# A change to a kernel

A Trainium2 kernel in Tile for eight cores. Each change is traced through the code before it is run; then its result is given, and at the end why.

## The inputs

From the reference program:

~~~python
kernel_name = 'mk_adj_resnorm_d1_adj_r2_e8f7cf'
~~~

The reference program's inputs, by name, type and shape, before any split over the cores:

~~~text
x: bfloat16 [32, 256, 384]
adj: bfloat16 [32, 256, 256]
L0_gnn_wq: bfloat16 [384, 384]
L0_gnn_bq: bfloat16 [384]
L0_gnn_wk: bfloat16 [384, 384]
L0_gnn_bk: bfloat16 [384]
L0_gnn_wv: bfloat16 [384, 384]
L0_gnn_bv: bfloat16 [384]
L0_gnn_wo: bfloat16 [384, 384]
L0_gnn_bo: bfloat16 [384]
L0_gnn_w1: bfloat16 [384, 1536]
L0_gnn_b1: bfloat16 [1536]
L0_gnn_w2: bfloat16 [1536, 384]
L0_gnn_b2: bfloat16 [384]
L0_gnn_alpha1: bfloat16 [384]
L0_gnn_gamma1: bfloat16 [384]
L0_gnn_alpha2: bfloat16 [384]
L0_gnn_gamma2: bfloat16 [384]
~~~

## The kernel

This version passes the check below.

~~~python
import concourse.bass as bass
from concourse import mybir
from concourse.libnrt import PhysicalAddress, get_fabric, logical_to_physical_core_id
BF = mybir.dt.bfloat16
F32 = mybir.dt.float32
ACT = mybir.ActivationFunctionType
ALU = mybir.AluOpType
NB, T, D, H, DH, F = 4, 256, 384, 8, 48, 1536
TOK = NB * T
SCALE = DH ** -0.5
def input_shard_spec():
    c = ("core_a", "core_b", "hbm")
    return {"x": (c, None, None), "adj": (c, None, None)}
def kernel(tc, ins, outs):
    nc = tc.nc
    out = outs[0]
    g = {k[7:]: v for k, v in ins.items() if k.startswith("L0_gnn_")}
    x, adj = ins["x"], ins["adj"]
    xf = x[:, :, :].rearrange("b t d -> (b t) d")
    with (
        tc.sbuf_pool(name="const", bufs=1) as cp,
        tc.sbuf_pool(name="work", bufs=2) as wp,
        tc.psum_pool(name="psA", bufs=2) as psA,
        tc.psum_pool(name="psB", bufs=2) as psB,
        tc.psum_pool(name="psT", bufs=2) as psT,
    ):
        xt = cp.tile([128, 8, D], BF, name="xt")
        wqk = wp.tile([128, 2, 3, D], BF, name="wqk", tag="pT")
        wq, wk = wqk[:, 0], wqk[:, 1]
        wv = cp.tile([128, 3, D], BF, name="wv")
        wo = cp.tile([128, 3, D], BF, name="wo")
        w1 = cp.tile([128, 3, F], BF, name="w1")
        w2 = cp.tile([128, 12, D], BF, name="w2")
        ad = wp.tile([128, NB, 2, T], BF, name="ad", tag="pT")
        R = cp.tile([32, 128], BF, name="R")
        ident = cp.tile([128, 128], BF, name="ident")
        ones = cp.tile([128, 128], BF, name="ones")
        wqp = cp.tile([128, 3, H, 64], BF, name="wqp")
        wkp = cp.tile([128, 3, H, 64], BF, name="wkp")
        va = cp.tile([128, 8, H, 50], BF, name="va")
        mhalf = cp.tile([128, 2], F32, name="mhalf")
        kw = {k: g[k][:, :].rearrange("(c p) f -> p c f", p=128) for k in ("wq", "wk", "wv", "wo", "w1", "w2")}
        xk = xf.rearrange("(n p) d -> p n d", p=128)
        nc.gpsimd.memset(ones[:], 1.0)
        nc.vector.memset(R[:], 0.0)
        nc.scalar.dma_start(out=wq, in_=kw["wq"])
        nc.sync.dma_start(out=xt[:, 0:4], in_=xk[:, 0:4])
        nc.scalar.dma_start(out=wk, in_=kw["wk"])
        nc.gpsimd.affine_select(out=ident[:], in_=ones[:], compare_op=ALU.is_equal, fill=0.0,
                                base=0, pattern=[[-1, 128]], channel_multiplier=1)
        for i, v_ in enumerate(("bq", "bk")):
            nc.gpsimd.dma_start(out=R[4 * i:4 * i + 4, :].rearrange("q (j e) -> q j e", j=2)[:, :, 0:DH],
                                in_=g[v_][:].rearrange("(q j d) -> q j d", q=4, j=2))
        for (v_, a, n) in (("bv", 8, 3), ("gamma1", 11, 3), ("b1", 14, 12)):
            nc.gpsimd.dma_start(out=R[a:a + n, :], in_=g[v_][:].rearrange("(n p) -> n p", p=128))
        nc.sync.dma_start(out=wv[:], in_=kw["wv"])
        nc.sync.dma_start(out=ad[:], in_=adj[:, :, :].rearrange("b (n p) k -> p b n k", p=128))
        nc.sync.dma_start(out=xt[:, 4:8], in_=xk[:, 4:8])
        nc.sync.dma_start(out=wo[:], in_=kw["wo"])
        rows = {}
        def load_row(v_):
            t_ = cp.tile([128, D], BF, name="r_" + v_)
            nc.sync.dma_start(out=t_[:], in_=g[v_][:].unsqueeze(0).broadcast_to([128, D]))
            rows[v_] = t_
        for v_ in ("bo", "alpha1", "gamma1", "b2"):
            load_row(v_)
        nc.sync.dma_start(out=w1[:], in_=kw["w1"])
        for v_ in ("alpha2", "gamma2"):
            load_row(v_)
        nc.sync.dma_start(out=w2[:], in_=kw["w2"])
        nc.vector.memset(wqp[:, :, :, DH:64], 0.0)
        nc.vector.memset(wkp[:, :, :, DH:64], 0.0)
        nc.vector.memset(va[:, :, :, DH:DH + 1], 1.0)
        nc.vector.memset(mhalf[:], -0.5)
        nc.vector.tensor_copy(wqp[:, :, :, 0:DH], wq.rearrange("p c (h e) -> p c h e", h=H))
        nc.vector.tensor_copy(wkp[:, :, :, 0:DH], wk.rearrange("p c (h e) -> p c h e", h=H))
        ptr = psT.tile([128, 32], BF, name="tp")
        nc.tensor.transpose(ptr[:], R[:], ident[0:32, 0:32])
        cols = cp.tile([128, 32], F32, name="cols")
        nc.vector.tensor_copy(cols[:], ptr[:])
        colb = cp.tile([128, 32], BF, name="colb")
        nc.vector.tensor_copy(colb[:], ptr[:])
        bqs = cp.tile([128, 4], F32, name="bqs")
        nc.vector.tensor_scalar(bqs[:], cols[:, 0:4], SCALE, None, ALU.mult)
        bvb = cp.tile([128, 3, 128], BF, name="bvb")
        nc.vector.tensor_copy(bvb[:], colb[:, 8:11].unsqueeze(2).broadcast_to([128, 3, 128]))
        qT = wp.tile([128, 4, TOK], BF, name="qT", tag="hT")
        kT = wp.tile([128, 4, TOK], BF, name="kT", tag="hT")
        ea = [cp.tile([128, 2, T], BF, name=f"ea{b}") for b in range(NB)]
        sums = cp.tile([128, 8, H], F32, name="sums")
        xT = [cp.tile([128, 3, 512], BF, name=f"xT{i}") for i in range(2)]
        x1T = [cp.tile([128, 3, 512], BF, name=f"x1T{i}") for i in range(2)]
        x1b = [cp.tile([128, D], BF, name=f"x1b{i}") for i in range(8)]
        xb = [cp.tile([128, D], BF, name=f"xb{i}") for i in range(8)]
        xg = [cp.tile([128, D], BF, name=f"xg{i}") for i in range(8)]
        every = cp.tile([128, 64, D], BF, name="every")
        mine = cp.tile([128, 8, D], BF, name="mine")
        rbo = cp.tile([128, D], BF, name="rbo")
        g1b = cp.tile([128, D], BF, name="g1b")
        def rstd(ssq, n, scale, eps):
            v_ = wp.tile([128, n], F32, name="rv")
            nc.gpsimd.tensor_scalar(v_[:], ssq, scale, eps, ALU.mult, ALU.add)
            r_ = wp.tile([128, n], F32, name="rr")
            nc.gpsimd.tensor_tensor(r_[:], v_[:], mhalf[:, 0:n], ALU.pow)
            return r_
        def x_transpose(n):
            pt = psT.tile([128, 3, 128], BF, name="tp")
            for c in range(3):
                nc.tensor.transpose(pt[:, c, :], xt[:, n, c * 128:(c + 1) * 128], ident[:])
            dst = xT[n // 4][:, :, (n % 4) * 128:(n % 4 + 1) * 128]
            if n % 2:
                nc.scalar.copy(dst, pt[:])
            else:
                nc.vector.tensor_copy(dst, pt[:])
        def adj_transpose(b):
            pa = psT.tile([128, 2, 2, 128], BF, name="tp")
            for kt in range(2):
                for qt in range(2):
                    nc.tensor.transpose(pa[:, kt, qt, :], ad[:, b, qt, kt * 128:(kt + 1) * 128], ident[:])
            nc.scalar.activation(ea[b][:], pa[:].rearrange("p k n t -> p k (n t)"), ACT.Exp)
        def qk(hf, pr):
            ts = slice(hf * 512, (hf + 1) * 512)
            ps = psA.tile([128, 2, 512], F32, name="s")
            for i, w_ in enumerate((wqp, wkp)):
                for c in range(3):
                    nc.tensor.matmul(ps[:, i, :], w_[:, c, 2 * pr:2 * pr + 2, :].rearrange("p h e -> p (h e)"),
                                     xT[hf][:, c, :], start=(c == 0), stop=(c == 2))
            nc.scalar.activation(qT[:, pr, ts], ps[:, 0, :], ACT.Identity, bias=bqs[:, pr:pr + 1], scale=SCALE)
            nc.vector.tensor_scalar(kT[:, pr, ts], ps[:, 1, :], cols[:, 4 + pr:5 + pr], None, ALU.add)
        def vproj(n):
            ps = psB.tile([128, D], F32, name="mm")
            for c in range(3):
                nc.tensor.matmul(ps[:], xT[n // 4][:, c, (n % 4) * 128:(n % 4 + 1) * 128], wv[:, c, :],
                                 start=(c == 0), stop=(c == 2))
            nc.vector.tensor_copy(va[:, n, :, 0:DH], ps[:].rearrange("p (h e) -> p h e", h=H))
        pTs = {}
        def scores(b, pr):
            if pr == 0:
                pTs[b] = wp.tile([128, H, 2, T], BF, name="pT", tag="pT")
            ps = psA.tile([128, 2, 512], F32, name="s")
            for kt in range(2):
                for j in range(2):
                    nc.tensor.matmul(ps[:, j, kt * 256:(kt + 1) * 256],
                                     kT[64 * j:64 * j + 64, pr, b * T + kt * 128: b * T + kt * 128 + 128],
                                     qT[64 * j:64 * j + 64, pr, b * T:(b + 1) * T], start=True, stop=True)
            e_ = wp.tile([128, 2, 512], BF, name="e_")
            nc.scalar.activation(e_[:], ps[:], ACT.Exp)
            nc.vector.tensor_tensor(pTs[b][:, 2 * pr:2 * pr + 2].rearrange("p j k t -> p j (k t)"), e_[:],
                                    ea[b][:].rearrange("p k t -> p (k t)").unsqueeze(1).broadcast_to([128, 2, 512]),
                                    ALU.mult)
        ctxs, xns = {}, {}
        def pv(n):
            b, qt = n // 2, n % 2
            pc = psB.tile([128, H, 49], F32, name="mm")
            for h in range(H):
                for kt in range(2):
                    nc.tensor.matmul(pc[:, h, :], pTs[b][:, h, kt, qt * 128:(qt + 1) * 128],
                                     va[:, 2 * b + kt, h, 0:49], start=(kt == 0), stop=(kt == 1))
            nc.vector.tensor_copy(sums[:, n, :], pc[:, :, 48])
            rs = wp.tile([128, H], F32, name="rs")
            nc.vector.reciprocal(rs[:], sums[:, n, :])
            ctxs[n] = wp.tile([128, H, DH], BF, name="ctx")
            nc.vector.tensor_tensor(ctxs[n][:], pc[:, :, 0:DH], rs[:].unsqueeze(2).broadcast_to([128, H, DH]), ALU.mult)
        def ctx_transpose(n):
            pt = psT.tile([128, 3, 128], BF, name="tp")
            c2 = ctxs[n][:].rearrange("p h e -> p (h e)")
            for c in range(3):
                nc.tensor.transpose(pt[:, c, :], c2[:, c * 128:(c + 1) * 128], ident[:])
            ctxs[n] = wp.tile([128, 3, 128], BF, name="ctxT")
            nc.scalar.copy(ctxs[n][:], pt[:])
        def wo_norm(n):
            po = psB.tile([128, D], F32, name="mm")
            for c in range(3):
                nc.tensor.matmul(po[:], ctxs[n][:, c, :], wo[:, c, :], start=(c == 0), stop=(c == 2))
            y = wp.tile([128, D], F32, name="y")
            nc.vector.tensor_tensor(y[:], po[:], xb[n][:], ALU.add)
            sq = wp.tile([128, D], BF, name="sq")
            ssq = wp.tile([128, 1], F32, name="ssq")
            nc.scalar.activation(sq[:], y[:], ACT.Square, accum_out=ssq[:])
            r_ = rstd(ssq[:], 1, 1.0 / D, 1e-6)
            xns[n] = wp.tile([128, D], BF, name="xn")
            nc.vector.scalar_tensor_tensor(xns[n][:], y[:], r_[:], rows["alpha1"][:], ALU.mult, ALU.mult)
            nc.gpsimd.tensor_tensor(x1b[n][:], xns[n][:], g1b[:], ALU.add)
        def x1_transpose(n):
            pt = psT.tile([128, 3, 128], BF, name="tp")
            for c in range(3):
                nc.tensor.transpose(pt[:, c, :], xns[n][:, c * 128:(c + 1) * 128], ident[:])
            nc.vector.tensor_tensor(x1T[n // 4][:, :, (n % 4) * 128:(n % 4 + 1) * 128], pt[:],
                                    cols[:, 11:14].unsqueeze(2).broadcast_to([128, 3, 128]), ALU.add)
        hTs = {}
        def ff1(hf, m2):
            if m2 == 0:
                hTs[hf] = wp.tile([128, 12, 512], BF, name="hT", tag="hT")
            ps = psA.tile([128, 2, 512], F32, name="s")
            for j in range(2):
                m = 2 * m2 + j
                for c in range(3):
                    nc.tensor.matmul(ps[:, j, :], w1[:, c, m * 128:(m + 1) * 128], x1T[hf][:, c, :],
                                     start=(c == 0), stop=(c == 2))
                nc.scalar.activation(hTs[hf][:, m, :], ps[:, j, :], ACT.Silu, bias=cols[:, 14 + m:15 + m])
        def residual_g(n):
            nc.gpsimd.tensor_tensor(xg[n][:], xt[:, n], rows["gamma2"][:], ALU.add)
        def ff2(n):
            hf, i = n // 4, n % 4
            pz = psB.tile([128, D], F32, name="mm")
            for m in range(12):
                nc.tensor.matmul(pz[:], hTs[hf][:, m, i * 128:(i + 1) * 128], w2[:, m, :], start=(m == 0), stop=(m == 11))
            y2 = wp.tile([128, D], F32, name="y2")
            nc.vector.tensor_tensor(y2[:], pz[:], x1b[n][:], ALU.add)
            sq = wp.tile([128, D], BF, name="sq")
            ssq = wp.tile([128, 1], F32, name="ssq")
            nc.scalar.activation(sq[:], y2[:], ACT.Square, accum_out=ssq[:])
            r_ = rstd(ssq[:], 1, 1.0 / D, 1e-6)
            v1 = wp.tile([128, D], F32, name="v1")
            nc.vector.tensor_tensor(v1[:], y2[:], rows["alpha2"][:], ALU.mult)
            v = wp.tile([128, D], F32, name="v")
            nc.vector.scalar_tensor_tensor(v[:], v1[:], r_[:], xg[n][:], ALU.mult, ALU.add)
            st = wp.tile([128, 6], F32, name="st")
            nc.vector.bn_stats(st[:], v[:])
            mv = wp.tile([128, 2], F32, name="mv")
            nc.vector.bn_aggr(mv[:], st[:])
            r2 = rstd(mv[:, 1:2], 1, 1.0, 1e-5)
            nc.vector.tensor_scalar(mine[:, n, :], v[:], mv[:, 0:1], r2[:], ALU.subtract, ALU.mult)
        def row_const():
            pr_ = psB.tile([128, D], F32, name="mm")
            for c in range(3):
                nc.tensor.matmul(pr_[:], bvb[:, c, :], wo[:, c, :], start=(c == 0), stop=(c == 2))
            nc.vector.tensor_tensor(rbo[:], pr_[:], rows["bo"][:], ALU.add)
            nc.gpsimd.tensor_tensor(g1b[:], rows["gamma1"][:], rows["b2"][:], ALU.add)
        def residual_b(n):
            nc.gpsimd.tensor_tensor(xb[n][:], xt[:, n], rbo[:], ALU.add)
        steps = """
        XT0 XT1 XT2 XT3 QK00 AT0 QK01 S00 QK02 S01 AT1 QK03 S02 VP0 S03 VP1 S10 VP2 S11 VP3 S12 AT2 AT3 S13
        RC RB0 RB1 XT4 XT5 PV0 XT6 PV1 XT7 QK10 CT0 CT1 RB2 RB3 QK11 WO0 S20 WO1 QK12 PV2 S21 PV3 XN0 QK13 XN1
        RB4 RB5 S22 CT2 CT3 VP4 S23 WO2 VP5 WO3 S30 VP6 VP7 S31 RB6 RB7 XN2 S32 XN3 PV4 S33 PV5
        FA00 CT4 CT5 FA01 WO4 WO5 PV6 FA02 PV7 RG0 RG1 XN4 FA03 XN5 CT6 CT7 FA04 WO6 FA05 WO7 RG2 RG3 FB0 XN6 FB1
        XN7 RG4 RG5 FB2 FB3 RG6 RG7 FA10 FA11 FA12 FA13 FA14 FA15 FB4 FB5 FB6 FB7
        """.split()
        call = dict(XT=x_transpose, AT=adj_transpose, QK=qk, S=scores, VP=vproj, PV=pv, CT=ctx_transpose, WO=wo_norm,
                    XN=x1_transpose, FA=ff1, FB=ff2, RC=row_const, RB=residual_b, RG=residual_g)
        for st_ in steps:
            k = st_.rstrip("0123456789")
            call[k](*(int(c) for c in st_[len(k):]))
        pieces = ((0, 4), (4, 6), (6, 7), (7, 8))
        ov = out[:, :, :].rearrange("(r b) (t p) d -> r p (b t) d", b=NB, p=128)
        fabric = get_fabric()
        with tc.collective(replica_groups=[list(range(8))], shared_outs=[every[:]], sems=len(pieces)) as cc:
            for gi, (lo, hi) in enumerate(pieces):
                slot = lambda r: every[:, lo * 8 + r * (hi - lo): lo * 8 + (r + 1) * (hi - lo), :]
                for arm in tc.SwitchCoreId([mybir.EngineType.Pool, mybir.EngineType.SP]):
                    rank = arm.logical % 8
                    first = arm.logical - rank
                    def address(r):
                        return PhysicalAddress.from_phys(logical_to_physical_core_id(first + r, arm.node_id_4),
                                                         node_id=arm.node_id_4)
                    def mask(r):
                        me, to = address(r), address(0)
                        return fabric.reachable_engines(me.rid, int(me.se_id), to.rid, int(to.se_id))
                    if rank:
                        to = address(0)
                        cc.remote_dma(slot(rank), mine[:, lo:hi, :], remote_sem=cc.sems[gi], pid=to.pnc,
                                      routing_id=to.rid, dma_engine_mask=mask(rank))
                    else:
                        nc.sync.dma_start(out=ov[0, :, lo:hi], in_=mine[:, lo:hi, :])
                        cc.wait_entry_barrier(synchronizes=[every[:]])
                        cc.wait_inc(cc.sems[gi], sum(bin(mask(r)).count("1") for r in range(1, 8)), acquire=[every[:]])
                        for r in range(1, 8):
                            nc.sync.dma_start(out=ov[r, :, lo:hi], in_=slot(r))
~~~

## The check

Each version is built for the chip and then run in the instruction-level simulator with its race detector on. The run must end, and the outputs must be finite and agree with the reference within bounds. A version can fail by a data race, a semaphore race, a deadlock, NaN or inf, wrong values, a read of memory that it has not written, or a refusal by the build. The simulator fills memory that was never written with NaN and refuses most reads of bytes that still belong to an earlier tile. Tile gives a tile its slot at its first write; tiles of one tag take their slots in the order in which the code first writes them, while other ready work may be reordered; a deadlock over slots is found when the kernel is built. The race detector takes semaphore waits and drains, with what follows from them, as order. Queue order serves between TensorE's matmuls and transposes, except in the row-tile case below; on another engine it does not order a compute instruction's write after an earlier compute instruction's read, whatever the distance. It also counts as data races, when nothing orders them, two engines on one PSUM bank and 32-partition quadrant, reads included; two matmuls from different row tiles of one tiling mode into one bank and quadrant; and two Pool instructions in which different Q7 cores both read or both write the same 16 partitions, the cores being counted from each operand's start partition. A wait on an engine's compute instruction covers its earlier compute instructions. Most reads of SBUF or PSUM bytes last written under another tensor's name are refused, padding included.

## Change 1, to the kernel above

~~~diff
--- before.py
+++ after.py
@@ -32,7 +32,10 @@
         w1 = cp.tile([128, 3, F], BF, name="w1")
         w2 = cp.tile([128, 12, D], BF, name="w2")
         ad = wp.tile([128, NB, 2, T], BF, name="ad", tag="pT")
-        R = cp.tile([32, 128], BF, name="R")
+        R = cp.tile([8, 128], BF, name="R")
+        R2 = cp.tile([18, 128], BF, name="R2")
+        warm = cp.tile([128, 512], BF, name="warm")
+        eps = cp.tile([128, 2], F32, name="eps")
         ident = cp.tile([128, 128], BF, name="ident")
         ones = cp.tile([128, 128], BF, name="ones")
         wqp = cp.tile([128, 3, H, 64], BF, name="wqp")
@@ -41,21 +44,23 @@
         mhalf = cp.tile([128, 2], F32, name="mhalf")
         kw = {k: g[k][:, :].rearrange("(c p) f -> p c f", p=128) for k in ("wq", "wk", "wv", "wo", "w1", "w2")}
         xk = xf.rearrange("(n p) d -> p n d", p=128)
+        nc.vector.memset(warm[:], 0.0)
+        nc.vector.memset(R[:], 0.0)
         nc.gpsimd.memset(ones[:], 1.0)
-        nc.vector.memset(R[:], 0.0)
+        nc.sync.dma_start(out=xt[:, 0:4], in_=xk[:, 0:4])
         nc.scalar.dma_start(out=wq, in_=kw["wq"])
-        nc.sync.dma_start(out=xt[:, 0:4], in_=xk[:, 0:4])
-        nc.scalar.dma_start(out=wk, in_=kw["wk"])
+        nc.sync.dma_start(out=wk, in_=kw["wk"])
         nc.gpsimd.affine_select(out=ident[:], in_=ones[:], compare_op=ALU.is_equal, fill=0.0,
                                 base=0, pattern=[[-1, 128]], channel_multiplier=1)
         for i, v_ in enumerate(("bq", "bk")):
-            nc.gpsimd.dma_start(out=R[4 * i:4 * i + 4, :].rearrange("q (j e) -> q j e", j=2)[:, :, 0:DH],
+            nc.scalar.dma_start(out=R[4 * i:4 * i + 4, :].rearrange("q (j e) -> q j e", j=2)[:, :, 0:DH],
                                 in_=g[v_][:].rearrange("(q j d) -> q j d", q=4, j=2))
         for (v_, a, n) in (("bv", 8, 3), ("gamma1", 11, 3), ("b1", 14, 12)):
-            nc.gpsimd.dma_start(out=R[a:a + n, :], in_=g[v_][:].rearrange("(n p) -> n p", p=128))
+            nc.gpsimd.dma_start(out=R2[a - 8:a - 8 + n, :], in_=g[v_][:].rearrange("(n p) -> n p", p=128))
         nc.sync.dma_start(out=wv[:], in_=kw["wv"])
-        nc.sync.dma_start(out=ad[:], in_=adj[:, :, :].rearrange("b (n p) k -> p b n k", p=128))
+        nc.sync.dma_start(out=ad[:, 0:2], in_=adj[0:2, :, :].rearrange("b (n p) k -> p b n k", p=128))
         nc.sync.dma_start(out=xt[:, 4:8], in_=xk[:, 4:8])
+        nc.sync.dma_start(out=ad[:, 2:4], in_=adj[2:4, :, :].rearrange("b (n p) k -> p b n k", p=128))
         nc.sync.dma_start(out=wo[:], in_=kw["wo"])
         rows = {}
         def load_row(v_):
@@ -72,18 +77,28 @@
         nc.vector.memset(wkp[:, :, :, DH:64], 0.0)
         nc.vector.memset(va[:, :, :, DH:DH + 1], 1.0)
         nc.vector.memset(mhalf[:], -0.5)
+        nc.vector.memset(eps[:, 0:1], 1e-6)
+        nc.vector.memset(eps[:, 1:2], 1e-5)
         nc.vector.tensor_copy(wqp[:, :, :, 0:DH], wq.rearrange("p c (h e) -> p c h e", h=H))
         nc.vector.tensor_copy(wkp[:, :, :, 0:DH], wk.rearrange("p c (h e) -> p c h e", h=H))
-        ptr = psT.tile([128, 32], BF, name="tp")
-        nc.tensor.transpose(ptr[:], R[:], ident[0:32, 0:32])
-        cols = cp.tile([128, 32], F32, name="cols")
-        nc.vector.tensor_copy(cols[:], ptr[:])
-        colb = cp.tile([128, 32], BF, name="colb")
-        nc.vector.tensor_copy(colb[:], ptr[:])
+        cols = cp.tile([128, 8], F32, name="cols")
+        cols2 = cp.tile([128, 18], F32, name="cols2")
         bqs = cp.tile([128, 4], F32, name="bqs")
-        nc.vector.tensor_scalar(bqs[:], cols[:, 0:4], SCALE, None, ALU.mult)
         bvb = cp.tile([128, 3, 128], BF, name="bvb")
-        nc.vector.tensor_copy(bvb[:], colb[:, 8:11].unsqueeze(2).broadcast_to([128, 3, 128]))
+        def warm_up(k):
+            pw = psA.tile([128, 2, 512], F32, name="s")
+            for i in range(k):
+                nc.tensor.matmul(pw[:, i % 2, :], warm[:, 0:128], warm[:], start=True, stop=True)
+        def columns1():
+            ptr = psT.tile([128, 8], BF, name="tp")
+            nc.tensor.transpose(ptr[:], R[:], ident[0:8, 0:8])
+            nc.vector.tensor_copy(cols[:], ptr[:])
+            nc.vector.tensor_scalar(bqs[:], cols[:, 0:4], SCALE, None, ALU.mult)
+        def columns2():
+            ptr = psT.tile([128, 18], BF, name="tp")
+            nc.tensor.transpose(ptr[:], R2[:], ident[0:18, 0:18])
+            nc.vector.tensor_copy(cols2[:], ptr[:])
+            nc.vector.tensor_copy(bvb[:], ptr[:, 0:3].unsqueeze(2).broadcast_to([128, 3, 128]))
         qT = wp.tile([128, 4, TOK], BF, name="qT", tag="hT")
         kT = wp.tile([128, 4, TOK], BF, name="kT", tag="hT")
         ea = [cp.tile([128, 2, T], BF, name=f"ea{b}") for b in range(NB)]
@@ -93,7 +108,7 @@
         x1b = [cp.tile([128, D], BF, name=f"x1b{i}") for i in range(8)]
         xb = [cp.tile([128, D], BF, name=f"xb{i}") for i in range(8)]
         xg = [cp.tile([128, D], BF, name=f"xg{i}") for i in range(8)]
-        every = cp.tile([128, 64, D], BF, name="every")
+        every = cp.tile([128, 56, D], BF, name="every")
         mine = cp.tile([128, 8, D], BF, name="mine")
         rbo = cp.tile([128, D], BF, name="rbo")
         g1b = cp.tile([128, D], BF, name="g1b")
@@ -102,6 +117,12 @@
             nc.gpsimd.tensor_scalar(v_[:], ssq, scale, eps, ALU.mult, ALU.add)
             r_ = wp.tile([128, n], F32, name="rr")
             nc.gpsimd.tensor_tensor(r_[:], v_[:], mhalf[:, 0:n], ALU.pow)
+            return r_
+        def rstd_act(ssq, scale, which):
+            v_ = wp.tile([128, 1], F32, name="rv")
+            nc.scalar.activation(v_[:], ssq, ACT.Sqrt, bias=eps[:, which:which + 1], scale=scale)
+            r_ = wp.tile([128, 1], F32, name="rr")
+            nc.vector.reciprocal(r_[:], v_[:])
             return r_
         def x_transpose(n):
             pt = psT.tile([128, 3, 128], BF, name="tp")
@@ -118,13 +139,17 @@
                 for qt in range(2):
                     nc.tensor.transpose(pa[:, kt, qt, :], ad[:, b, qt, kt * 128:(kt + 1) * 128], ident[:])
             nc.scalar.activation(ea[b][:], pa[:].rearrange("p k n t -> p k (n t)"), ACT.Exp)
-        def qk(hf, pr):
-            ts = slice(hf * 512, (hf + 1) * 512)
+        def qk(hf, pr, evacuate=True):
             ps = psA.tile([128, 2, 512], F32, name="s")
             for i, w_ in enumerate((wqp, wkp)):
                 for c in range(3):
                     nc.tensor.matmul(ps[:, i, :], w_[:, c, 2 * pr:2 * pr + 2, :].rearrange("p h e -> p (h e)"),
                                      xT[hf][:, c, :], start=(c == 0), stop=(c == 2))
+            if evacuate:
+                qk_evacuate(hf, pr, ps)
+            return ps
+        def qk_evacuate(hf, pr, ps):
+            ts = slice(hf * 512, (hf + 1) * 512)
             nc.scalar.activation(qT[:, pr, ts], ps[:, 0, :], ACT.Identity, bias=bqs[:, pr:pr + 1], scale=SCALE)
             nc.vector.tensor_scalar(kT[:, pr, ts], ps[:, 1, :], cols[:, 4 + pr:5 + pr], None, ALU.add)
         def vproj(n):
@@ -186,7 +211,7 @@
             for c in range(3):
                 nc.tensor.transpose(pt[:, c, :], xns[n][:, c * 128:(c + 1) * 128], ident[:])
             nc.vector.tensor_tensor(x1T[n // 4][:, :, (n % 4) * 128:(n % 4 + 1) * 128], pt[:],
-                                    cols[:, 11:14].unsqueeze(2).broadcast_to([128, 3, 128]), ALU.add)
+                                    cols2[:, 3:6].unsqueeze(2).broadcast_to([128, 3, 128]), ALU.add)
         hTs = {}
         def ff1(hf, m2):
             if m2 == 0:
@@ -197,7 +222,7 @@
                 for c in range(3):
                     nc.tensor.matmul(ps[:, j, :], w1[:, c, m * 128:(m + 1) * 128], x1T[hf][:, c, :],
                                      start=(c == 0), stop=(c == 2))
-                nc.scalar.activation(hTs[hf][:, m, :], ps[:, j, :], ACT.Silu, bias=cols[:, 14 + m:15 + m])
+                nc.scalar.activation(hTs[hf][:, m, :], ps[:, j, :], ACT.Silu, bias=cols2[:, 6 + m:7 + m])
         def residual_g(n):
             nc.gpsimd.tensor_tensor(xg[n][:], xt[:, n], rows["gamma2"][:], ALU.add)
         def ff2(n):
@@ -210,7 +235,7 @@
             sq = wp.tile([128, D], BF, name="sq")
             ssq = wp.tile([128, 1], F32, name="ssq")
             nc.scalar.activation(sq[:], y2[:], ACT.Square, accum_out=ssq[:])
-            r_ = rstd(ssq[:], 1, 1.0 / D, 1e-6)
+            r_ = rstd_act(ssq[:], 1.0 / D, 0) if hf else rstd(ssq[:], 1, 1.0 / D, 1e-6)
             v1 = wp.tile([128, D], F32, name="v1")
             nc.vector.tensor_tensor(v1[:], y2[:], rows["alpha2"][:], ALU.mult)
             v = wp.tile([128, D], F32, name="v")
@@ -219,7 +244,7 @@
             nc.vector.bn_stats(st[:], v[:])
             mv = wp.tile([128, 2], F32, name="mv")
             nc.vector.bn_aggr(mv[:], st[:])
-            r2 = rstd(mv[:, 1:2], 1, 1.0, 1e-5)
+            r2 = rstd_act(mv[:, 1:2], 1.0, 1) if hf else rstd(mv[:, 1:2], 1, 1.0, 1e-5)
             nc.vector.tensor_scalar(mine[:, n, :], v[:], mv[:, 0:1], r2[:], ALU.subtract, ALU.mult)
         def row_const():
             pr_ = psB.tile([128, D], F32, name="mm")
@@ -230,39 +255,57 @@
         def residual_b(n):
             nc.gpsimd.tensor_tensor(xb[n][:], xt[:, n], rbo[:], ALU.add)
         steps = """
-        XT0 XT1 XT2 XT3 QK00 AT0 QK01 S00 QK02 S01 AT1 QK03 S02 VP0 S03 VP1 S10 VP2 S11 VP3 S12 AT2 AT3 S13
+        WU12 XT0 XT1 XT2 XT3 QC AT0 QK01 S00 QK02 S01 AT1 QK03 S02 VP0 S03 VP1 S10 VP2 S11 VP3 S12 AT2 AT3 S13
         RC RB0 RB1 XT4 XT5 PV0 XT6 PV1 XT7 QK10 CT0 CT1 RB2 RB3 QK11 WO0 S20 WO1 QK12 PV2 S21 PV3 XN0 QK13 XN1
         RB4 RB5 S22 CT2 CT3 VP4 S23 WO2 VP5 WO3 S30 VP6 VP7 S31 RB6 RB7 XN2 S32 XN3 PV4 S33 PV5
         FA00 CT4 CT5 FA01 WO4 WO5 PV6 FA02 PV7 RG0 RG1 XN4 FA03 XN5 CT6 CT7 FA04 WO6 FA05 WO7 RG2 RG3 FB0 XN6 FB1
         XN7 RG4 RG5 FB2 FB3 RG6 RG7 FA10 FA11 FA12 FA13 FA14 FA15 FB4 FB5 FB6 FB7
         """.split()
-        call = dict(XT=x_transpose, AT=adj_transpose, QK=qk, S=scores, VP=vproj, PV=pv, CT=ctx_transpose, WO=wo_norm,
+        def qk_first():
+            ps = qk(0, 0, False)
+            columns1()
+            columns2()
+            qk_evacuate(0, 0, ps)
+        call = dict(QC=qk_first, WU=warm_up, XT=x_transpose, AT=adj_transpose, QK=qk, S=scores, VP=vproj, PV=pv, CT=ctx_transpose, WO=wo_norm,
                     XN=x1_transpose, FA=ff1, FB=ff2, RC=row_const, RB=residual_b, RG=residual_g)
-        for st_ in steps:
-            k = st_.rstrip("0123456789")
-            call[k](*(int(c) for c in st_[len(k):]))
-        pieces = ((0, 4), (4, 6), (6, 7), (7, 8))
+        def run(names):
+            for st_ in names:
+                k = st_.rstrip("0123456789")
+                arg = st_[len(k):]
+                call[k](*([int(arg)] if k == "WU" else (int(c) for c in arg)))
         ov = out[:, :, :].rearrange("(r b) (t p) d -> r p (b t) d", b=NB, p=128)
         fabric = get_fabric()
-        with tc.collective(replica_groups=[list(range(8))], shared_outs=[every[:]], sems=len(pieces)) as cc:
-            for gi, (lo, hi) in enumerate(pieces):
-                slot = lambda r: every[:, lo * 8 + r * (hi - lo): lo * 8 + (r + 1) * (hi - lo), :]
-                for arm in tc.SwitchCoreId([mybir.EngineType.Pool, mybir.EngineType.SP]):
-                    rank = arm.logical % 8
-                    first = arm.logical - rank
-                    def address(r):
-                        return PhysicalAddress.from_phys(logical_to_physical_core_id(first + r, arm.node_id_4),
-                                                         node_id=arm.node_id_4)
-                    def mask(r):
-                        me, to = address(r), address(0)
-                        return fabric.reachable_engines(me.rid, int(me.se_id), to.rid, int(to.se_id))
+        pieces = ((0, 4), (4, 6), (6, 7), (7, 8))
+        def exchange(cc, which):
+            for arm in tc.SwitchCoreId([mybir.EngineType.Pool, mybir.EngineType.SP]):
+                rank = arm.logical % 8
+                first = arm.logical - rank
+                def address(r):
+                    return PhysicalAddress.from_phys(logical_to_physical_core_id(first + r, arm.node_id_4),
+                                                     node_id=arm.node_id_4)
+                def mask(r):
+                    me, to = address(r), address(0)
+                    return fabric.reachable_engines(me.rid, int(me.se_id), to.rid, int(to.se_id))
+                for gi in which:
+                    lo, hi = pieces[gi]
+                    w = hi - lo
                     if rank:
                         to = address(0)
-                        cc.remote_dma(slot(rank), mine[:, lo:hi, :], remote_sem=cc.sems[gi], pid=to.pnc,
-                                      routing_id=to.rid, dma_engine_mask=mask(rank))
+                        cc.remote_dma(every[:, lo * 7 + (rank - 1) * w: lo * 7 + rank * w, :], mine[:, lo:hi, :],
+                                      remote_sem=cc.sems[gi], pid=to.pnc, routing_id=to.rid, dma_engine_mask=mask(rank))
                     else:
                         nc.sync.dma_start(out=ov[0, :, lo:hi], in_=mine[:, lo:hi, :])
-                        cc.wait_entry_barrier(synchronizes=[every[:]])
+                        if gi == 0:
+                            cc.wait_entry_barrier(synchronizes=[every[:]])
                         cc.wait_inc(cc.sems[gi], sum(bin(mask(r)).count("1") for r in range(1, 8)), acquire=[every[:]])
-                        for r in range(1, 8):
-                            nc.sync.dma_start(out=ov[r, :, lo:hi], in_=slot(r))
+                        got = every[:, lo * 7:hi * 7].rearrange("p (r t) d -> p r t d", t=w)
+                        for t in range(w):
+                            nc.sync.dma_start(out=ov[1:8, :, lo + t].rearrange("r p d -> p r d"), in_=got[:, :, t])
+        cut = steps.index("FA12")
+        with tc.collective(replica_groups=[list(range(8))], shared_outs=[every[:]], sems=len(pieces)) as cc:
+            with tc.manual_schedule(engines={mybir.EngineType.PE}):
+                run(steps[:cut])
+            exchange(cc, [0])
+            with tc.manual_schedule(engines={mybir.EngineType.PE}):
+                run(steps[cut:])
+            exchange(cc, [1, 2, 3])
~~~

### Trace

1. Diff in order.
 - Tiles: `R` becomes `[8,128]`; new `R2 [18,128]`, `warm [128,512]`, `eps [128,2]`.
 - Loads: DVE memsets move up; `wk` goes to the sync queue; `bq`/`bk` go to the scalar queue; `bv`, `gamma1`, `b1` go into `R2`; `ad` arrives in two halves.
 - `cols` becomes 8 wide, `cols2` 18 wide, `colb` goes; `warm_up` uses tag "s", `columns1`/`columns2` use "tp".
 - `every` shrinks from 64 to 56 rows; `rstd_act` is added on "rv"/"rr".
 - `qk` is split into matmuls and evacuation; indices into `cols2` change; `ff2` picks its rstd by `hf`.
 - Steps gain `WU12` and `QC`; `exchange` replaces the loop, with one `wait_entry_barrier` call; the output DMAs are regrouped by t; all steps run under `tc.manual_schedule` on PE, inside `tc.collective`, cut at FA12.

2. Are all bytes of `R` and `R2` written? `nc.vector.memset(R[:], 0.0)` covers `R`, then the DMAs write rows 0-3 and 4-7, columns 0-47 and 64-111. The pads stay zero. In `R2`, `a - 8` gives rows 0-2 (bv), 3-5 (gamma1), 6-17 (b1): 18 rows of 128, complete without a memset.

3. Column indices. Old `cols[:, 11:14]` becomes `cols2[:, 3:6]`, gamma1. Old `14+m` becomes `6+m`; m=0 gives 6, m=5 gives 11, m=11 gives 17, the last column. `bvb` takes `ptr[:, 0:3]`, bv. `bqs` uses 0:4 and the kT bias uses 4+pr, at most 7, inside `cols`. All match.

4. The transposes write 8 and 18 bf16 elements per partition. The Trainium skill on PSUM says a 2-byte transpose writes pairs as whole words; both counts are even with unit step, so no half-word is lost. The identity slices `ident[0:8, 0:8]` and `ident[0:18, 0:18]` match the input partitions. Readers are on DVE, in a "tp" bank that the tile owns.

5. `warm_up(12)`: `warm` is zeroed by DVE first. The matmuls put 512 fp32 in `pw[:, 0]` or `pw[:, 1]`, one bank each, every one with start=True. Nothing reads them. QC takes the second "s" slot, QK01 takes the first again. Both old and new writers are K=128 matmuls on PE, not different row tiles, so queue order serves there.

6. QC: `qk(0, 0, False)` fills `ps`; `columns1` and `columns2` run; `qk_evacuate` then reads `bqs` and `cols`, both written by then. "tp" goes XT2, XT3, ptr, ptr; each waits for copies two tiles back, which need nothing later.

7. Does fixed PE order deadlock over "pT"? The tag has two slots: `wqk` and `ad` first. `pTs[0]` takes the slot of `wqk` after the `wqp`/`wkp` copies. `pTs[1]` is first written by the DVE multiply of S10, and it needs `ad` free, yet AT2 and AT3 come after S12 in PE order.
 - S10 and S11 matmuls use the two "s" slots. Their Exps write the two `e_` slots, free once the S02 and S03 multiplies into `pTs[0]` are done.
 - S12 needs only the "s" slot that the S10 Exp frees. Its own Exp waits for `e_`, but PE goes on.
 - AT2 and AT3 need "tp" slots from AT0 and AT1, whose Exps come earlier. VP2 and VP3 need "mm" slots freed by the copies of VP0 and VP1.
 So AT3 is reached, `ad` is released, S10's multiply runs, and S13 gets the slot of S11. The suspected cycle does not close.

8. Other tags in that order. `pTs[2]` (S20) follows PV0 and PV1; `pTs[3]` (S30) follows PV2 and PV3. `hTs[0]` and `hTs[1]` take the slots of qT and kT after S33. "ctx": CT0 and CT1 precede PV2; CT4 and CT5 precede PV6. "ctxT": WO0 and WO1 precede CT2. "xn": XN0 and XN1 precede WO2, XN4 and XN5 precede WO6. FB0 follows FA05. Operands: S20 follows QK10, S23 follows QK13, PV4 follows VP4/VP5, FA00 follows XN3, FA10 follows XN7. Each PE wait is on something earlier.

9. `rstd_act`: inside it `eps` is the tile, not the parameter of `rstd`; its columns hold 1e-6 and 1e-5. ACT computes Sqrt(scale·in + eps), DVE takes the reciprocal, so the result is the same 1/sqrt. The bias is a `[128,1]` fp32 operand, and the variance or mean of squares plus eps is positive, so no NaN arises. "rv" and "rr" keep shape `[128,1]`.

10. Driver: `"QC"` passes an empty generator; `"WU12"` passes 12; QK passes two digits. `steps.index("FA12")` is after FA11, and FB0-FB3 come before FA10, so `mine[:, 0:4]` is complete for `exchange(cc, [0])`. Later writes touch rows 4-7 of `mine` only. RG4-RG7 are before the cut, and hf=1 leaves Pool out, so Pool and SP have no compute behind the first exchange.

11. Layout of `every`: pieces occupy 0-27, 28-41, 42-48, 49-55. For piece (4,6), rank 1 writes 28-29, rank 7 writes 40-41. The reader's `(r t)` with t=2 gives 28+2(rank-1)+t. Piece (7,8): rank 7 writes row 55, the last. Output `ov[1:8, :, lo + t]` becomes `[128,7,384]`, equal to `got[:, :, t]`. Ranks and tokens line up.

12. Semaphores: one per piece; the total awaited is still the sum of mask bits over r=1..7, and each sender passes the same mask. `cc.wait_entry_barrier` is now called once, on rank 0, at gi=0. Could a later piece arrive unguarded? Pieces are disjoint rows, nothing local writes `every`, and each read follows `cc.wait_inc(cc.sems[gi], ..., acquire=[every[:]])`. The definitions of `collective`, `SwitchCoreId` and `manual_schedule` are not printed; whether the builder demands the barrier per acquire cannot be told here.

13. Cross-core cycle? Rank 0's SP waits for other ranks' data; those ranks wait on nothing from rank 0 past entry. PE, ACT and DVE do not wait on SP's output DMAs. No cycle appears.

14. Space: `every` loses 6144 bytes per partition; `R2` and `warm` add about 1280. SBUF shrinks. PSUM remains 4+2+2 banks.

15. Weighing: no fault was found. The riskiest point is fixed PE order around S10-S13 with `ad` still in a "pT" slot; `e_` at two buffers and the "tp" slots close it. Next is the collective now spanning the compute, with a single `wait_entry_barrier` call; `wait_inc` with `acquire` orders each read. The forecast is a pass, the remaining doubt being the unprinted scheduling and collective helpers.

Verdict before the run: it passes the check (chance of passing: 80 in 100).

### Result

The version passed the check.

## Why change 1 passed

A near version read memory that it had not written, or went out of bounds:

~~~text
concourse.bass_interp.WorkerFailure: Worker process crashed during simulation: 1 (exit code 1), 2 (exit code 1), 3 (exit code 1), 4 (exit code 1), 5 (exit code 1), 6 (exit code 1), 7 (exit code 1), 8 (exit code 1)
Worker 1 raised RuntimeError: Attempt to read data for sbuf tensor bqs_167 (id: 31) accessed memory that's uninitialized
(The other workers' errors are in this exception's `raised`, and on stderr.)
~~~

From that version to this one:

~~~diff
--- before.py
+++ after.py
@@ -140,6 +140,5 @@
                     nc.tensor.transpose(pa[:, kt, qt, :], ad[:, b, qt, kt * 128:(kt + 1) * 128], ident[:])
             nc.scalar.activation(ea[b][:], pa[:].rearrange("p k n t -> p k (n t)"), ACT.Exp)
-        def qk(hf, pr):
-            ts = slice(hf * 512, (hf + 1) * 512)
+        def qk(hf, pr, evacuate=True):
             ps = psA.tile([128, 2, 512], F32, name="s")
             for i, w_ in enumerate((wqp, wkp)):
@@ -147,4 +146,9 @@
                     nc.tensor.matmul(ps[:, i, :], w_[:, c, 2 * pr:2 * pr + 2, :].rearrange("p h e -> p (h e)"),
                                      xT[hf][:, c, :], start=(c == 0), stop=(c == 2))
+            if evacuate:
+                qk_evacuate(hf, pr, ps)
+            return ps
+        def qk_evacuate(hf, pr, ps):
+            ts = slice(hf * 512, (hf + 1) * 512)
             nc.scalar.activation(qT[:, pr, ts], ps[:, 0, :], ACT.Identity, bias=bqs[:, pr:pr + 1], scale=SCALE)
             nc.vector.tensor_scalar(kT[:, pr, ts], ps[:, 1, :], cols[:, 4 + pr:5 + pr], None, ALU.add)
@@ -252,5 +256,5 @@
             nc.gpsimd.tensor_tensor(xb[n][:], xt[:, n], rbo[:], ALU.add)
         steps = """
-        WU12 XT0 XT1 XT2 XT3 QK00 CA CB AT0 QK01 S00 QK02 S01 AT1 QK03 S02 VP0 S03 VP1 S10 VP2 S11 VP3 S12 AT2 AT3 S13
+        WU12 XT0 XT1 XT2 XT3 QC AT0 QK01 S00 QK02 S01 AT1 QK03 S02 VP0 S03 VP1 S10 VP2 S11 VP3 S12 AT2 AT3 S13
         RC RB0 RB1 XT4 XT5 PV0 XT6 PV1 XT7 QK10 CT0 CT1 RB2 RB3 QK11 WO0 S20 WO1 QK12 PV2 S21 PV3 XN0 QK13 XN1
         RB4 RB5 S22 CT2 CT3 VP4 S23 WO2 VP5 WO3 S30 VP6 VP7 S31 RB6 RB7 XN2 S32 XN3 PV4 S33 PV5
@@ -258,5 +262,10 @@
         XN7 RG4 RG5 FB2 FB3 RG6 RG7 FA10 FA11 FA12 FA13 FA14 FA15 FB4 FB5 FB6 FB7
         """.split()
-        call = dict(WU=warm_up, CA=columns1, CB=columns2, XT=x_transpose, AT=adj_transpose, QK=qk, S=scores, VP=vproj, PV=pv, CT=ctx_transpose, WO=wo_norm,
+        def qk_first():
+            ps = qk(0, 0, False)
+            columns1()
+            columns2()
+            qk_evacuate(0, 0, ps)
+        call = dict(QC=qk_first, WU=warm_up, XT=x_transpose, AT=adj_transpose, QK=qk, S=scores, VP=vproj, PV=pv, CT=ctx_transpose, WO=wo_norm,
                     XN=x1_transpose, FA=ff1, FB=ff2, RC=row_const, RB=residual_b, RG=residual_g)
         def run(names):
~~~

The easiest place to break was the first QK evacuation. In the passing kernel above, `bqs` and `cols` were filled before any step ran. Change 1 moves those writes into `columns1()`, called in the middle of the steps, so the order of the code now decides whether the bias exists when it is read. `qk_first` issues the matmuls with `qk(0, 0, False)`, then `columns1()`, which writes `cols` and `bqs`, then `columns2()`, and only then `qk_evacuate(0, 0, ps)`. The ACT line `bias=bqs[:, pr:pr + 1]` and the DVE line with `cols[:, 4 + pr:5 + pr]` therefore come after their writers, and every later QK step does too.

The near version listed `QK00 CA CB`, and its `qk` evacuated inside the call. The activation for `QK00` was traced ahead of `columns1`, so no earlier write of `bqs` existed for it to depend on. The message names exactly that tensor: `bqs_167` "accessed memory that's uninitialized". `cols` was equally early in that version, though the message does not reach it.

The rule comes from the code and the message: a read is ordered only after writes that the code issues before it.

On a chip. No chip run of this version is shown, and a pass in the simulator leaves that open.

The trace in hindsight. The forecast was right. Step 6 decided it: it puts `columns1` before `qk_evacuate` and finds `bqs` and `cols` "both written by then", which is the point where the near version failed. Step 15 ranks the `ad` slot around S10-S13 first instead; that risk was also real to check, and step 7 closes it.



Recounted: `every` piece starts 0, 28, 42, 49 and last row 55; 6144 bytes saved; `cols2` last column 17. Steps 12 and 15 left open the unprinted helpers: the pass settles that one `wait_entry_barrier` serves all four pieces here, and that the build accepts the manual PE order inside the collective.

To carry over. When a setup computation is moved from before a step list into it, check for every tile it writes that each reader, including an evacuation hidden inside a helper, is issued after that write in the code.
